# A change to a kernel

A Trainium2 kernel in raw Bass. Each change is traced through the code before it is run; then its result is given, and at the end why.

## The kernel

This version passes the check below. Parts that the changes do not touch are left out, as marked.

~~~python
import concourse.bass as bass
from concourse import mybir
from contextlib import ExitStack
def sandwich_kernel(nc, x, ln_gb, w_pairs, qk_bias, bv, w0, b0, router_t, down_t, up_r, out, xnt_dram, sums_dram):
    fp32, fp32r, bf16 = mybir.dt.float32, mybir.dt.float32r, mybir.dt.bfloat16
    ALU = mybir.AluOpType
    ACT = mybir.ActivationFunctionType
    AX = mybir.AxisListType
    P = 128
    T, E = x.shape
    B = 4
    S = T // B
    QB = S // P
    HD = w0.shape[0]
    D = 64
    PAIRS = HD // P
    N = B * PAIRS
    STEPS = 2 * QB
    HALF = S // 2
    HB = QB // 2
    EXPERTS = router_t.shape[1]
    RANK = P // EXPERTS
    EPS = 1e-5
    SCALE = D ** -0.5
    MASKED = -1e30
    TURNS = [[(c, min(4, QB - k // 2 - c)) for c in range(0, QB - k // 2, 4)] for k in range(STEPS)]
    TURN0 = [sum(len(t) for t in TURNS[:k]) for k in range(STEPS)]
    NTURN = sum(len(t) for t in TURNS)
    EVACS = NTURN // 2
    EVACS0 = TURN0[STEPS // 2] // 2
    W_DMAS, STACK_DMAS = 4, 6
    A_LINKS, B_LINKS = 9, 21
    ctx = ExitStack()
    with ctx:
        def sb(name, shape, dt=fp32):
            return ctx.enter_context(nc.sbuf_tensor(name, shape, dt))
        def ps(name, shape, dt=fp32):
            return ctx.enter_context(nc.psum_tensor(name, shape, dt))
        def sem(name):
            return ctx.enter_context(nc.semaphore(name))
# ... lines 41 to 56 left out
        q_raw = sb("q_raw", [P, S])
        k_raw = sb("k_raw", [P, S])
        q_low = sb("q_low", [P, S], fp32r)
        stacks = [sb(f"stacks{i}", [P, 6, S], fp32r) for i in range(2)]
        QA, QBS, KHA, KHB, KLA, KLB = range(6)
# ... lines 62 to 70 left out
        o_raw = sb("o_raw", [P, S])
        o_norm = sb("o_norm", [P, S])
# ... lines 73 to 77 left out
        y_a = sb("y_a", [P, QB, E])
        z_a = sb("z_a", [P, QB, E])
        zt_a = sb("zt_a", [P, S])
# ... lines 81 to 98 left out
        s_xnt = sem("s_xnt")
        s_xnt_out = sem("s_xnt_out")
# ... lines 101 to 122 left out
        s_q_out = sem("s_q_out")
        s_k_out = sem("s_k_out")
        s_q_high = sem("s_q_high")
        s_k_high = sem("s_k_high")
        s_cut = sem("s_cut")
        s_q_cut = sem("s_q_cut")
        s_k_cut = sem("s_k_cut")
        s_stack = sem("s_stack")
        s_v = sem("s_v")
        s_v_out = sem("s_v_out")
# ... lines 133 to 138 left out
        s_o_out = sem("s_o_out")
        s_inv = sem("s_inv")
        s_inv_out = sem("s_inv_out")
        s_inv_row = sem("s_inv_row")
        s_norm = sem("s_norm")
        s_w0p = sem("s_w0p")
        s_acc = sem("s_acc")
        block = ctx.enter_context(nc.Block())
        def pairs(eng, body):
            def sided(c, after, before):
                for i in range(4):
                    body(c * PAIRS + 1 + i, (1 + i) % 2, False, False, (i, c, after, before))
            def plain(c, count):
                with eng.Fori(0, count) as t:
                    body(c * PAIRS + t * 2 + 5, 1, False, False, None)
                    body(c * PAIRS + t * 2 + 6, 0, False, False, None)
            body(0, 0, True, False, None)
            sided(0, False, True)
            plain(0, (PAIRS - 4) // 2)
            with eng.Fori(1, B - 1) as c:
                sided(c, True, True)
                plain(c, (PAIRS - 4) // 2)
            sided(B - 1, True, False)
            plain(B - 1, (PAIRS - 6) // 2)
            body(N - 1, 1, False, True, None)
        def reach(eng, semaphore, count):
            if not (isinstance(count, int) and count == 0):
                eng.wait_ge(semaphore, count)
        @block.sync
        def _(sp):
            def load_x(dst, c, done):
                sp.dma_start(dst[:], x[bass.ds(c * S, S), :].rearrange("(t p) e -> p t e", p=P)).then_inc(done, 16)
            def load_weights(n, with_x=True):
                p, b, column = n % PAIRS, (n // PAIRS) * S, (n % PAIRS) * P
                sp.dma_start(wt[:].rearrange("p a c -> p (a c)"),
                             w_pairs[bass.ds(p, 1), :, :].rearrange("o p n -> (o p) n")).then_inc(s_w, 16)
                sp.dma_start(bias_col[:], qk_bias[bass.ds(p, 1), :, :].rearrange("o p n -> (o p) n")).then_inc(s_w, 16)
                sp.dma_start(bv_row[:], bv[0:1, bass.ds(column, P)].to_broadcast([P, P])).then_inc(s_w, 16)
                if with_x:
                    sp.dma_start(xnt[:], xnt_dram[:, bass.ds(b, S)]).then_inc(s_w, 16)
            def build_stacks(n, parity):
                st, q_lo = stacks[parity][:].bitcast(fp32), q_low[:].bitcast(fp32)
                sp.wait_ge(s_q_cut, n + 1)
                sp.dma_start(st[D:P, QA, :], q_lo[0:D, :]).then_inc(s_stack, 16)
                sp.dma_start(st[0:D, QBS, :], q_lo[D:P, :]).then_inc(s_stack, 16)
                sp.wait_ge(s_k_cut, n + 1)
                for k in (KHA, KLA):
                    sp.dma_start(st[D:P, k, :], st[0:D, k, :]).then_inc(s_stack, 16)
                for k in (KHB, KLB):
                    sp.dma_start(st[0:D, k, :], st[D:P, k, :]).then_inc(s_stack, 16)
            def spread_sums(g):
                sp.wait_ge(s_inv, g + 1)
                sp.dma_start(sums_dram.rearrange("h p i -> p h i"), inv_sums[:]).then_inc(s_inv_out, 16)
                sp.wait_ge(s_inv_out, 16 * (g + 1))
                for h in range(2):
                    sp.dma_start(inv_row[h * D:(h + 1) * D, :],
                                 sums_dram[h:h + 1, :, :].rearrange("o p i -> o (p i)").to_broadcast([D, S])
                                 ).then_inc(s_inv_row, 16)
            def store_xnt(c, src):
                sp.dma_start(xnt_dram[:, bass.ds(c * S, S)], src[:]).then_inc(s_xnt_out, 16)
            def store_result(c):
                sp.wait_ge(s_res, c + 1)
                sp.dma_start(out[bass.ds(c * S, S), :].rearrange("(t p) e -> p t e", p=P), res_b[:]).then_inc(s_out, 16)
# ... lines 202 to 208 left out
            build_stacks(0, 0)
            sp.wait_ge(s_v_out, 2)
            sp.wait_ge(s_k_out, 2)
            sp.wait_ge(s_xnt_out, 16)
            load_weights(1)
            def pair(g, parity, first, last, side):
                i, c, after, before = side or (None, 0, False, False)
                if i == 0 and after:
                    load_x(x_b, c - 1, s_xb)
                if i == 0 and before:
                    load_x(x_a, c + 1, s_xa)
                if i == 3 and before:
                    sp.wait_ge(s_xnt, 2 * c + 4)
                if not first:
                    spread_sums(g - 1)
                if i == 3 and before:
                    store_xnt(c + 1, zt_a)
                if i == 3 and after:
                    store_result(c - 1)
                if not last:
                    build_stacks(g + 1, 1 - parity)
                    sp.wait_ge(s_v_out, 2 * g + 4)
                    sp.wait_ge(s_k_out, 2 * g + 4)
                    load_weights((g + 2) % N)
                if i == 3 and before:
                    sp.wait_ge(s_xnt_out, 16 * (c + 2))
                if not first:
                    sp.wait_ge(s_acc, 2 * g)
                sp.dma_start(w0_sb[:], w0[bass.ds((g % PAIRS) * P, P), :]).then_inc(s_w0, 16)
            pairs(sp, pair)
            load_x(x_b, B - 1, s_xb)
            spread_sums(N - 1)
            store_result(B - 1)
# ... lines 242 to 244 left out
        def _(pool):
# ... lines 246 to 265 left out
            def inverse_roots(norm, c):
                made, done, count = (s_va, s_pa, c * 2 + 1 + norm) if norm < 2 else (s_vb, s_pb, c * 3 + norm - 1)
                pool.wait_ge(made, count)
                m = moments[norm]
                nc.gpsimd.tensor_tensor(m[:, 6, :], m[:, 5, :], minus_half[:], ALU.pow).then_inc(done, 1)
                pool.wait_ge(done, count)
            def start_acc(c):
                pool.wait_ge(s_z, c + 1)
                nc.gpsimd.tensor_tensor(acc[:, bass.ds(c * QB, QB), :], y_a[:],
                                        b0_row[:].unsqueeze(1).to_broadcast([P, QB, E]), ALU.add).then_inc(s_y, 1)
                pool.wait_ge(s_y, c + 1)
            def add_x(c):
                pool.wait_ge(s_xb, 16 * (c + 1))
                pool.wait_ge(s_r, c + 1)
                nc.gpsimd.tensor_tensor(x_b[:], x_b[:], res_b[:], ALU.add).then_inc(s_x1, 1)
                pool.wait_ge(s_x1, c + 1)
            def add_x1(c):
                pool.wait_ge(s_n3, c + 1)
                nc.gpsimd.tensor_tensor(res_b[:], res_b[:], x_b[:], ALU.add).then_inc(s_res, 1)
                pool.wait_ge(s_res, c + 1)
            inverse_roots(0, 0)
            inverse_roots(1, 0)
            start_acc(0)
            def low(dst, src, hi):
                return nc.gpsimd.tensor_tensor(dst, src, hi.bitcast(fp32), ALU.subtract)
            def cut_q(n, parity, first):
                st = stacks[parity]
                pool.wait_ge(s_q_high, n + 1)
                if not first:
                    pool.wait_ge(s_k_cut, n)
                    pool.wait_ge(s_stack, 16 * STACK_DMAS * n)
                low(q_low[0:D, :], q_raw[0:D, :], st[0:D, QA, :]).then_inc(s_cut, 1)
                pool.wait_ge(s_cut, 2 * n + 1)
                low(q_low[D:P, :], q_raw[D:P, :], st[D:P, QBS, :]).then_inc(s_q_cut, 1)
            def cut_k(n, parity):
                st = stacks[parity]
                if isinstance(n, int) and n <= 1:
                    pool.wait_ge(s_q_cut, n + 1)
                else:
                    reach(pool, s_norm, 2 * (n - 1))
                pool.wait_ge(s_k_high, n + 1)
                low(st[0:D, KLA, :], k_raw[0:D, :], st[0:D, KHA, :]).then_inc(s_cut, 1)
                pool.wait_ge(s_cut, 2 * n + 2)
                low(st[D:P, KLB, :], k_raw[D:P, :], st[D:P, KHB, :]).then_inc(s_k_cut, 1)
            def normalise(g, before, count):
                inv = inv_row[:].rearrange("p (q i) -> p i q", i=QB)
                pool.wait_ge(before, count)
                pool.wait_ge(s_inv_row, 32 * (g + 1))
                reach(pool, s_w0p, 2 * g)
                for half in range(2):
                    pool.wait_ge(s_o_out, 2 * g + 1 + half)
                    if half:
                        pool.wait_ge(s_norm, 2 * g + 1)
                    q = slice(half * HALF, (half + 1) * HALF)
                    nc.gpsimd.tensor_tensor(o_norm[:, q].rearrange("p (i q) -> p i q", q=P),
                                            o_raw[:, q].rearrange("p (i q) -> p i q", q=P),
                                            inv[:, half * HB:(half + 1) * HB, :], ALU.mult).then_inc(s_norm, 1)
            cut_q(0, 0, True)
            cut_k(0, 0)
            def pair(g, parity, first, last, side):
                i, c, after, before = side or (None, 0, False, False)
                if not last:
                    if i == 2 and before:
                        pool.wait_ge(s_k_cut, g + 1)
                        inverse_roots(1, c + 1)
                    cut_q(g + 1, 1 - parity, False)
                if (i == 0 and after) or (i in (1, 2) and before):
                    pool.wait_ge(s_q_cut, g + 2)
                if i == 0 and after:
                    inverse_roots(2, c - 1)
                    add_x(c - 1)
                if i == 1 and before:
                    inverse_roots(0, c + 1)
                if i == 2 and before:
                    start_acc(c + 1)
                if not first:
                    normalise(g - 1, *((s_k_cut, N) if last else (s_q_cut, g + 2)))
                if not last:
                    cut_k(g + 1, 1 - parity)
                if i in (0, 2) and after:
                    pool.wait_ge(s_k_cut, g + 2)
                    if i == 0:
                        inverse_roots(3, c - 1)
                    else:
                        inverse_roots(4, c - 1)
                        add_x1(c - 1)
            pairs(pool, pair)
            normalise(N - 1, s_norm, 2 * (N - 1))
            pool.wait_ge(s_norm, 2 * N)
            inverse_roots(2, B - 1)
            add_x(B - 1)
# ... lines 357 to 360 left out
        def _(pe):
            def turn_four(src, a):
                for j in range(4):
                    last = nc.tensor.transpose(pp[:, j * P:(j + 1) * P], src[:, 4 * a + j, :], ident[:])
                return last
# ... lines 366 to 394 left out
            def project(n, part):
                if part == 0:
                    pe.wait_ge(s_w, 16 * W_DMAS * (n + 1) - 16)
                c = part % 2
                nc.tensor.matmul(pp[:], wt[:, part // 2, :], xnt[:, c * HALF:(c + 1) * HALF],
                                 start=True, stop=True).then_inc(s_qk, 1)
            def project_v(n, c):
                for j in range(4):
                    t = 4 * c + j
                    last = nc.tensor.matmul(pp[:, j * P:(j + 1) * P], xnt[:, t * P:(t + 1) * P], wt[:, 2, :],
                                            start=True, stop=True)
                last.then_inc(s_v, 1)
# ... lines 407 to 420 left out
            def turn(g, k):
                pe.wait_ge(s_exp, STEPS * g + k + 1)
                for n, (c0, m) in enumerate(TURNS[k]):
                    t = TURN0[k] + n
                    if t >= 2 or not (isinstance(g, int) and g == 0):
                        pe.wait_ge((s_ta, s_td)[t % 2], EVACS * g + t // 2)
                    for j in range(m):
                        last = nc.tensor.transpose(tp[t % 2][:, j * P:(j + 1) * P],
                                                   probs[k % 2][:, (c0 + j) * P:(c0 + j + 1) * P], ident[:])
                    last.then_inc(s_turn, 1)
            def outputs(g, parity, half, blocks):
                for j in blocks:
                    w = min(HB, j + 1 - half * HB) * P
                    for h in range(2):
                        src = (turned0 if half == 0 else turned1)[:, h, j - half * HB, 0:w]
                        last = nc.tensor.matmul(po[h * D:(h + 1) * D, 0:w], v_sb[parity][:, j, h * D:(h + 1) * D],
                                                src, start=(j == QB - 1), stop=(j == half * HB))
                if j == half * HB:
                    last.then_inc((s_pv0, s_pv1)[half], 1)
            def project_out(g, c):
                pe.wait_ge(s_norm, 2 * g + 1 + c)
                if c == 0:
                    pe.wait_ge(s_w0, 16 * (g + 1))
                for j in range(4):
                    t = 4 * c + j
                    last = nc.tensor.matmul(pp[:, j * P:(j + 1) * P], o_norm[:, t * P:(t + 1) * P], w0_sb[:],
                                            start=True, stop=True)
                last.then_inc(s_w0p, 1)
            project(0, 0)
            pe.wait_ge(s_q_out, 1)
            project(0, 1)
            pe.wait_ge(s_q_out, 2)
            project(0, 2)
            pe.wait_ge(s_k_out, 1)
            project(0, 3)
            pe.wait_ge(s_k_out, 2)
            project_v(0, 0)
            pe.wait_ge(s_v_out, 1)
            project_v(0, 1)
            AFTER = {1: {2: (turn_u, 0), 4: (turn_u, 1), 6: (logits,), 9: (project_down, 0), 11: (project_down, 1),
                         12: (project_up, 0), 13: (project_up, 1)}}
            BEFORE = {2: {4: (turn_z, 0), 6: (turn_z, 1)}}
            def pair(g, parity, first, last, side):
                n = g + 1
                i, c, after, before = side or (None, 0, False, False)
                busy = []
                def pp_after(semaphore, count):
                    if busy:
                        pe.wait_ge(*busy.pop())
                    else:
                        reach(pe, semaphore, count)
                before_step = {2: (s_q_out, 2 * n + 2), 4: (s_k_out, 2 * n + 1), 6: (s_k_out, 2 * n + 2),
                               9: (s_v_out, 2 * n + 2), 11: (s_acc, 2 * g - 1), 12: (s_acc, 2 * g - 1),
                               13: (s_acc, 2 * g - 1)}
                for k in range(STEPS):
                    if k == 0:
                        pe.wait_ge(s_stack, 16 * STACK_DMAS * (g + 1))
                    if k > 1 or not first:
                        pe.wait_ge(s_exp, STEPS * g + k - 1)
                    scores(g, parity, k)
                    if k == 0 and not last:
                        pp_after(*((s_v_out, 2) if first else (s_acc, 2 * (g - 1))))
                        project(n, 0)
                    if k == 1 and not last:
                        pp_after(s_q_out, 2 * n + 1)
                        project(n, 1)
                    if k == 2 and not first:
                        pe.wait_ge(s_ta, EVACS * g)
                        pe.wait_ge(s_td, EVACS * g)
                        pe.wait_ge(s_o_out, 2 * g - 1)
                        outputs(g - 1, 1 - parity, 1, (7,))
                    if k == 3 and not last:
                        pp_after(s_q_out, 2 * n + 2)
                        project(n, 2)
                    if k == 4 and not first:
                        outputs(g - 1, 1 - parity, 1, (6,))
                    if k == 5 and not last:
                        pp_after(s_k_out, 2 * n + 1)
                        project(n, 3)
                    if k == 6 and not first:
                        outputs(g - 1, 1 - parity, 1, (5, 4))
                    if k == 7 and not last:
                        pp_after(s_k_out, 2 * n + 2)
                        project_v(n, 0)
                    if k == 8 and not last:
                        pp_after(s_v_out, 2 * n + 1)
                        project_v(n, 1)
                    if k == 9:
                        pe.wait_ge(s_ta, EVACS * g + EVACS0)
                        pe.wait_ge(s_td, EVACS * g + EVACS0)
                        if not first:
                            pe.wait_ge(s_o_out, 2 * g)
                        outputs(g, parity, 0, (7,))
                    if k == 10 and not first:
                        pp_after(s_v_out, 2 * (g + 1) if last else 2 * n + 2)
                        project_out(g - 1, 0)
                    if 11 <= k <= 13:
                        outputs(g, parity, 0, (17 - k,))
                    if k == 14:
                        outputs(g, parity, 0, (3, 2, 1, 0))
                    if k == 15 and not first:
                        pp_after(s_acc, 2 * (g - 1) + 1)
                        project_out(g - 1, 1)
                    for wanted, table, b in ((after, AFTER, c - 1), (before, BEFORE, c + 1)):
                        if wanted and k in table.get(i, {}):
                            use, *part = table[i][k]
                            pp_after(*before_step[k])
                            busy.append(use(b, *part))
                    if k:
                        turn(g, k - 1)
                    elif not first:
                        turn(g - 1, STEPS - 1)
# ... lines 533 to 536 left out
            pe.wait_ge(s_td, EVACS * N)
            pe.wait_ge(s_o_out, 2 * g + 1)
            outputs(g, 1, 1, (7, 6, 5, 4))
            pe.wait_ge(s_acc, 2 * g)
            project_out(g, 0)
            pe.wait_ge(s_acc, 2 * g + 1)
# ... lines 543 to 552 left out
        def _(act):
            act.wait_ge(s_small, 16 * 5)
            def take_z(c, a, dst):
                act.wait_ge(s_zt, c * 2 + a + 1)
                nc.scalar.activation(dst[:, a * 512:(a + 1) * 512], pp[:], ACT.Identity,
                                     bias=ln_col[:, 1:2], scale=ln_col[:, 0:1]).then_inc(s_xnt, 1)
            def take_u(c, a):
                act.wait_ge(s_ut, c * 2 + a + 1)
                nc.scalar.copy(u_t[:, a * 512:(a + 1) * 512], pp[:]).then_inc(s_ut_out, 1)
            def spread_first(c):
                act.wait_ge(s_ut_out, c * 2 + 1)
                nc.scalar.copy(first_tok[:], u_t[:, 0:1].to_broadcast([P, P])).then_inc(s_first, 1)
            def exp_logits(c):
                act.wait_ge(s_lm, c + 1)
                nc.scalar.activation(gate[:, 2, :], gate[:, 0, :], ACT.Exp, bias=gate[:, 1, 0:1]).then_inc(s_ge, 1)
            def take_down(c, a):
                act.wait_ge(s_gate, c + 1)
                act.wait_ge(s_down, c * 2 + a + 1)
                nc.scalar.activation(dg_t[:, a * 512:(a + 1) * 512], pp[:], ACT.Copy,
                                     scale=gate[:, 7, 0:1]).then_inc(s_dg, 1)
            take_z(0, 0, xnt)
            take_z(0, 1, xnt)
            def take_k(n, c, wait):
                act.wait_ge(s_qk, 4 * n + 3 + c)
                if wait:
                    act.wait_ge(s_k_cut, n)
                nc.scalar.activation(k_raw[:, c * HALF:(c + 1) * HALF], pp[:], ACT.Identity,
                                     bias=bias_col[:, 1:2]).then_inc(s_k_out, 1)
            def take_o(g, half):
                act.wait_ge((s_pv0, s_pv1)[half], g + 1)
                if not (isinstance(g, int) and g == 0):
                    act.wait_ge(s_norm, 2 * (g - 1) + 1 + half)
                nc.scalar.copy(o_raw[:, half * HALF:(half + 1) * HALF], po[:]).then_inc(s_o_out, 1)
            def take_turn(g, k):
                i, h = k // 2, k % 2
                for n, (c0, m) in enumerate(TURNS[k]):
                    t = TURN0[k] + n
                    if t % 2:
                        continue
                    reach(act, s_pv0 if i < HB else s_pv1, g)
                    act.wait_ge(s_turn, NTURN * g + t + 1)
                    dst, at = (turned0, 0) if i < HB else (turned1, HB)
                    nc.scalar.copy(dst[:, h, i + c0 - at:i + c0 - at + m, (i - at) * P:(i - at + 1) * P],
                                   tp[0][:, 0:m * P].rearrange("p (j q) -> p j q", q=P)).then_inc(s_ta, 1)
            act.wait_ge(s_w, 16 * W_DMAS - 16)
            take_k(0, 0, False)
            take_k(0, 1, False)
            AFTER = {1: {2: lambda b: (take_u(b, 0), spread_first(b)), 4: lambda b: take_u(b, 1),
                         7: exp_logits, 9: lambda b: take_down(b, 0), 11: lambda b: take_down(b, 1)}}
            BEFORE = {2: {4: lambda b: take_z(b, 0, zt_a), 6: lambda b: take_z(b, 1, zt_a)}}
            def pair(g, parity, first, last, side):
                stage, c, after, before = side or (None, 0, False, False)
                for k in range(STEPS):
                    i, h = k // 2, k % 2
                    width = (QB - i) * P
                    act.wait_ge(s_max, STEPS * g + k + 1)
                    if k == 0 and not first:
                        act.wait_ge(s_inv, g)
                    nc.scalar.activation(probs[k % 2][:, 0:width], sc[k % 2][:, 0:width], ACT.Exp,
                                         bias=neg_max[:, k:k + 1],
                                         accum_out=sums[parity][:, h, i:i + 1]).then_inc(s_exp, 1)
                    if k == 3 and not last:
                        take_k(g + 1, 0, True)
                    if k == 5 and not last:
                        take_k(g + 1, 1, True)
                    if k == 6 and not first:
                        take_o(g - 1, 1)
                    if k == 14:
                        take_o(g, 0)
                    for wanted, table, b in ((after, AFTER, c - 1), (before, BEFORE, c + 1)):
                        if wanted and k in table.get(stage, {}):
                            table[stage][k](b)
                    if k:
                        take_turn(g, k - 1)
                    elif not first:
                        take_turn(g - 1, STEPS - 1)
# ... lines 629 to 639 left out
        def _(dve):
# ... lines 641 to 646 left out
            def chain_of(norm):
                return s_da if norm < 2 else s_db
            def norm_stats(norm, src, c, a):
                for t in range(4 * a, 4 * a + 4):
                    last = nc.vector.bn_stats(stats[norm][:, t, :], src[:, t, :])
                if a:
                    link(last, chain_of(norm), c)
            def norm_moments(norm, c):
                m, by = moments[norm], chain_of(norm)
                me, qe, mo, qo = (stats[norm][:, :, a:a + 1].rearrange("p t o -> p (t o)") for a in (1, 2, 4, 5))
                nc.vector.tensor_tensor(m[:, 0, :], me, mo, ALU.add)
                nc.vector.tensor_tensor(m[:, 1, :], me, mo, ALU.subtract)
                link(nc.vector.tensor_tensor(m[:, 2, :], qe, qo, ALU.add), by, c)
                nc.vector.tensor_scalar(m[:, 3, :], m[:, 0, :], 0.5, None, ALU.mult)
                link(nc.vector.tensor_tensor(m[:, 4, :], m[:, 1, :], m[:, 1, :], ALU.mult), by, c)
                link(nc.vector.scalar_tensor_tensor(out=m[:, 4, :], in0=m[:, 4, :], scalar=E / 4,
                                                    in1=m[:, 2, :], op0=ALU.mult, op1=ALU.add), by, c)
                nc.vector.tensor_scalar(m[:, 5, :], m[:, 4, :], 1.0 / E, EPS, ALU.mult,
                                        ALU.add).then_inc(s_va if norm < 2 else s_vb, 1)
# ... lines 666 to 672 left out
            def acc_of(c):
                return acc[:, bass.ds(c * QB, QB), :]
            def a1_stats(c, a):
                if a == 0:
                    dve.wait_ge(s_xa, 16 * (c + 1))
                norm_stats(0, x_a, c, a)
            def a1_apply(c):
                link(norm_apply(0, y_a, x_a, c), s_da, c)
            def a2_apply(c):
                norm_apply(1, z_a, y_a, c).then_inc(s_z, 1)
            def b1_apply(c):
                norm_apply(2, res_b, acc_of(c), c).then_inc(s_r, 1)
            def b2_stats(c, a):
                if a == 0:
                    dve.wait_ge(s_x1, c + 1)
                norm_stats(3, x_b, c, a)
            def b2_apply(c):
                norm_apply(3, u_b, x_b, c).then_inc(s_u, 1)
# ... lines 691 to 713 left out
            def take_up(c, a):
                dve.wait_ge(s_up, c * 2 + a + 1)
                f = u_b[:, 4 * a:4 * a + 4, :]
                nc.vector.tensor_tensor(f, pp[:].rearrange("p (j e) -> p j e", e=E), f, ALU.add).then_inc(s_f, 1)
            def b3_stats(c, a):
                dve.wait_ge(s_f, c * 2 + a + 1)
                norm_stats(4, u_b, c, a)
            def b3_apply(c):
                norm_apply(4, res_b, u_b, c).then_inc(s_n3, 1)
            AFTER = {0: {0: lambda b: norm_stats(2, acc_of(b), b, 0), 1: lambda b: norm_stats(2, acc_of(b), b, 1),
                         3: lambda b: norm_moments(2, b), 5: b1_apply,
                         9: lambda b: b2_stats(b, 0), 10: lambda b: b2_stats(b, 1), 11: lambda b: norm_moments(3, b),
                         14: b2_apply},
                     1: {6: take_logits, 7: rank_logits, 8: make_gate, 12: lambda b: take_up(b, 0),
                         13: lambda b: take_up(b, 1)},
                     2: {8: lambda b: b3_stats(b, 0), 9: lambda b: b3_stats(b, 1), 10: lambda b: norm_moments(4, b),
                         13: b3_apply}}
            BEFORE = {1: {0: lambda b: a1_stats(b, 0), 1: lambda b: a1_stats(b, 1), 3: lambda b: norm_moments(0, b),
                          5: a1_apply, 14: lambda b: norm_stats(1, y_a, b, 0), 15: lambda b: norm_stats(1, y_a, b, 1)},
                      2: {0: lambda b: norm_moments(1, b), 3: a2_apply}}
            def in_turn(tables, c):
                for table in tables:
                    for step in sorted(table):
                        table[step](c)
            dve.wait_ge(s_small, 16 * 5)
            dve.wait_ge(s_const, 3)
            in_turn((BEFORE[1], BEFORE[2]), 0)
            def take_q(n, c, wait):
                dve.wait_ge(s_qk, 4 * n + 1 + c)
                if wait:
                    dve.wait_ge(s_q_cut, n)
                nc.vector.tensor_scalar(q_raw[:, c * HALF:(c + 1) * HALF], pp[:], bias_col[:, 0:1], SCALE,
                                        ALU.add, ALU.mult).then_inc(s_q_out, 1)
            def high_q(n, parity):
                dve.wait_ge(s_q_out, 2 * n + 2)
                nc.vector.tensor_copy(stacks[parity][0:D, QA, :], q_raw[0:D, :])
                nc.vector.tensor_copy(stacks[parity][D:P, QBS, :], q_raw[D:P, :]).then_inc(s_q_high, 1)
            def high_k(n, parity):
                dve.wait_ge(s_k_out, 2 * n + 2)
                nc.vector.tensor_copy(stacks[parity][0:D, KHA, :], k_raw[0:D, :])
                nc.vector.tensor_copy(stacks[parity][D:P, KHB, :], k_raw[D:P, :]).then_inc(s_k_high, 1)
            def take_v(n, parity, c, wait):
                dve.wait_ge(s_v, 2 * n + 1 + c)
                if wait:
                    reach(dve, s_pv1, n - 1)
                nc.vector.tensor_tensor(v_sb[parity][:, 4 * c:4 * c + 4, :],
                                        pp[:].rearrange("p (j d) -> p j d", d=P),
                                        bv_row[:].unsqueeze(1).to_broadcast([P, 4, P]), ALU.add).then_inc(s_v_out, 1)
            def take_turn(g, k):
                i, h = k // 2, k % 2
                for n, (c0, m) in enumerate(TURNS[k]):
                    t = TURN0[k] + n
                    if t % 2 == 0:
                        continue
                    reach(dve, s_pv0 if i < HB else s_pv1, g)
                    dve.wait_ge(s_turn, NTURN * g + t + 1)
                    dst, at = (turned0, 0) if i < HB else (turned1, HB)
                    nc.vector.tensor_copy(dst[:, h, i + c0 - at:i + c0 - at + m, (i - at) * P:(i - at + 1) * P],
                                          tp[1][:, 0:m * P].rearrange("p (j q) -> p j q", q=P)).then_inc(s_td, 1)
            def invert_sums(g, parity):
                dve.wait_ge(s_exp, STEPS * (g + 1))
                reach(dve, s_inv_out, 16 * g)
                reach(dve, s_norm, 2 * g)
                nc.vector.reciprocal(inv_sums[:], sums[parity][:]).then_inc(s_inv, 1)
            def add_out(g, c):
                dve.wait_ge(s_w0p, 2 * g + 1 + c)
                reach(dve, s_acc, 2 * g)
                a = acc[:].rearrange("p t e -> p (t e)")[:, bass.ds((g // PAIRS) * (QB * E) + c * 512, 512)]
                nc.vector.tensor_tensor(a, pp[:], a, ALU.add).then_inc(s_acc, 1)
            dve.wait_ge(s_w, 16 * W_DMAS - 16)
            take_q(0, 0, False)
            take_q(0, 1, False)
            high_q(0, 0)
            high_k(0, 0)
            take_v(0, 0, 0, False)
            take_v(0, 0, 1, False)
            def pair(g, parity, first, last, side):
                stage, c, after, before = side or (None, 0, False, False)
                for k in range(STEPS):
                    i, h = k // 2, k % 2
                    width = (QB - i) * P
                    dve.wait_ge(s_score, STEPS * g + k + 1)
                    nc.vector.tensor_reduce(neg_max[:, k:k + 1], sc[k % 2][:, 0:width], AX.X, ALU.max,
                                            negate=True).then_inc(s_max, 1)
                    if k == 0 and not first:
                        invert_sums(g - 1, 1 - parity)
                    if k < 2 and not last:
                        take_q(g + 1, k, True)
                    if k == 2 and not last:
                        high_q(g + 1, 1 - parity)
                    if k == 6 and not last:
                        high_k(g + 1, 1 - parity)
                    if k in (7, 8) and not last:
                        take_v(g + 1, 1 - parity, k - 7, not first)
                    if k == 10 and not first:
                        add_out(g - 1, 0)
                    if k == 15 and not first:
                        add_out(g - 1, 1)
                    for wanted, table, b in ((after, AFTER, c - 1), (before, BEFORE, c + 1)):
                        if wanted and k in table.get(stage, {}):
                            table[stage][k](b)
                    if k:
                        take_turn(g, k - 1)
                    elif not first:
                        take_turn(g - 1, STEPS - 1)
            pairs(dve, pair)
            take_turn(N - 1, STEPS - 1)
            invert_sums(N - 1, 1)
            add_out(N - 1, 0)
            add_out(N - 1, 1)
            dve.wait_ge(s_acc, 2 * N)
            in_turn((AFTER[0], AFTER[1], AFTER[2]), B - 1)
def kernel(**inputs):
    import numpy as np
    import concourse.bacc as bacc
    from concourse import mybir as mb
    from concourse.bass_utils import run_bass_kernel_spmd as run
    def a(name):
        return np.asarray(inputs[name])
    x = a("L0_attn_x")
    pairs = a("L0_attn_wq").shape[1] // 128
    def by_pair(w):
        return w.reshape(w.shape[0], pairs, 128).transpose(1, 0, 2)
# ... lines 837 to 852 left out
    args = {n: nc.dram_tensor(n, v.shape, mb.dt.from_np(v.dtype), kind="ExternalInput").ap() for n, v in arrays.items()}
    out = nc.dram_tensor("out", arrays["x"].shape, f32, kind="ExternalOutput").ap()
    xnt = nc.dram_tensor("xnt_dram", (128, arrays["x"].shape[0]), f32).ap()
    sums = nc.dram_tensor("sums_dram", (2, 128, 8), f32).ap()
# ... lines 857 to 860 left out
~~~

## The check

Each version is built for the chip and then run in the instruction-level simulator with its race detector on. The run must end, and the outputs must be finite and agree with the reference within bounds. A version can fail by a data race, a semaphore race, a deadlock, NaN or inf, wrong values, a read of memory that it has not written, or a refusal by the build. The simulator fills memory that was never written with NaN and refuses most reads of bytes that still belong to an earlier tile.

## Change 1, to the kernel above

~~~diff
--- before.py
+++ after.py
@@ -217,24 +217,23 @@
                     load_x(x_b, c - 1, s_xb)
                 if i == 0 and before:
                     load_x(x_a, c + 1, s_xa)
-                if i == 3 and before:
-                    sp.wait_ge(s_xnt, 2 * c + 4)
                 if not first:
                     spread_sums(g - 1)
-                if i == 3 and before:
-                    store_xnt(c + 1, zt_a)
-                if i == 3 and after:
-                    store_result(c - 1)
                 if not last:
                     build_stacks(g + 1, 1 - parity)
                     sp.wait_ge(s_v_out, 2 * g + 4)
                     sp.wait_ge(s_k_out, 2 * g + 4)
                     load_weights((g + 2) % N)
-                if i == 3 and before:
-                    sp.wait_ge(s_xnt_out, 16 * (c + 2))
                 if not first:
                     sp.wait_ge(s_acc, 2 * g)
+                if i == 3 and before:
+                    sp.wait_ge(s_xnt, 2 * c + 4)
                 sp.dma_start(w0_sb[:], w0[bass.ds((g % PAIRS) * P, P), :]).then_inc(s_w0, 16)
+                if i == 3 and before:
+                    store_xnt(c + 1, zt_a)
+                    sp.wait_ge(s_xnt_out, 16 * (c + 2))
+                if i == 3 and after:
+                    store_result(c - 1)
             pairs(sp, pair)
             load_x(x_b, B - 1, s_xb)
             spread_sums(N - 1)
@@ -292,7 +291,10 @@
                 st = stacks[parity]
                 pool.wait_ge(s_q_high, n + 1)
                 if not first:
-                    pool.wait_ge(s_k_cut, n)
+                    if isinstance(n, int) and n == 1:
+                        pool.wait_ge(s_k_cut, 1)
+                    else:
+                        pool.wait_ge(s_norm, 2 * n - 3)
                     pool.wait_ge(s_stack, 16 * STACK_DMAS * n)
                 low(q_low[0:D, :], q_raw[0:D, :], st[0:D, QA, :]).then_inc(s_cut, 1)
                 pool.wait_ge(s_cut, 2 * n + 1)
@@ -307,30 +309,27 @@
                 low(st[0:D, KLA, :], k_raw[0:D, :], st[0:D, KHA, :]).then_inc(s_cut, 1)
                 pool.wait_ge(s_cut, 2 * n + 2)
                 low(st[D:P, KLB, :], k_raw[D:P, :], st[D:P, KHB, :]).then_inc(s_k_cut, 1)
-            def normalise(g, before, count):
+            def normalise(g, half, before, count):
                 inv = inv_row[:].rearrange("p (q i) -> p i q", i=QB)
                 pool.wait_ge(before, count)
-                pool.wait_ge(s_inv_row, 32 * (g + 1))
+                if half == 0:
+                    pool.wait_ge(s_inv_row, 32 * (g + 1))
                 reach(pool, s_w0p, 2 * g)
-                for half in range(2):
-                    pool.wait_ge(s_o_out, 2 * g + 1 + half)
-                    if half:
-                        pool.wait_ge(s_norm, 2 * g + 1)
-                    q = slice(half * HALF, (half + 1) * HALF)
-                    nc.gpsimd.tensor_tensor(o_norm[:, q].rearrange("p (i q) -> p i q", q=P),
-                                            o_raw[:, q].rearrange("p (i q) -> p i q", q=P),
-                                            inv[:, half * HB:(half + 1) * HB, :], ALU.mult).then_inc(s_norm, 1)
+                pool.wait_ge(s_o_out, 2 * g + 1 + half)
+                q = slice(half * HALF, (half + 1) * HALF)
+                nc.gpsimd.tensor_tensor(o_norm[:, q].rearrange("p (i q) -> p i q", q=P),
+                                        o_raw[:, q].rearrange("p (i q) -> p i q", q=P),
+                                        inv[:, half * HB:(half + 1) * HB, :], ALU.mult).then_inc(s_norm, 1)
             cut_q(0, 0, True)
             cut_k(0, 0)
             def pair(g, parity, first, last, side):
                 i, c, after, before = side or (None, 0, False, False)
+                if not first:
+                    normalise(g - 1, 0, s_k_cut, N if last else g + 1)
                 if not last:
-                    if i == 2 and before:
-                        pool.wait_ge(s_k_cut, g + 1)
-                        inverse_roots(1, c + 1)
                     cut_q(g + 1, 1 - parity, False)
-                if (i == 0 and after) or (i in (1, 2) and before):
-                    pool.wait_ge(s_q_cut, g + 2)
+                    if side:
+                        pool.wait_ge(s_q_cut, g + 2)
                 if i == 0 and after:
                     inverse_roots(2, c - 1)
                     add_x(c - 1)
@@ -338,19 +337,24 @@
                     inverse_roots(0, c + 1)
                 if i == 2 and before:
                     start_acc(c + 1)
+                if i == 3 and after:
+                    inverse_roots(4, c - 1)
                 if not first:
-                    normalise(g - 1, *((s_k_cut, N) if last else (s_q_cut, g + 2)))
+                    normalise(g - 1, 1, *((s_norm, 2 * g - 1) if last else (s_q_cut, g + 2)))
+                if i == 3 and after:
+                    pool.wait_ge(s_norm, 2 * g)
+                    add_x1(c - 1)
                 if not last:
                     cut_k(g + 1, 1 - parity)
-                if i in (0, 2) and after:
-                    pool.wait_ge(s_k_cut, g + 2)
-                    if i == 0:
-                        inverse_roots(3, c - 1)
-                    else:
-                        inverse_roots(4, c - 1)
-                        add_x1(c - 1)
+                    if i in (0, 1):
+                        pool.wait_ge(s_k_cut, g + 2)
+                if i == 0 and after:
+                    inverse_roots(3, c - 1)
+                if i == 1 and before:
+                    inverse_roots(1, c + 1)
             pairs(pool, pair)
-            normalise(N - 1, s_norm, 2 * (N - 1))
+            normalise(N - 1, 0, s_norm, 2 * N - 2)
+            normalise(N - 1, 1, s_norm, 2 * N - 1)
             pool.wait_ge(s_norm, 2 * N)
             inverse_roots(2, B - 1)
             add_x(B - 1)
@@ -457,21 +461,15 @@
             project_v(0, 0)
             pe.wait_ge(s_v_out, 1)
             project_v(0, 1)
-            AFTER = {1: {2: (turn_u, 0), 4: (turn_u, 1), 6: (logits,), 9: (project_down, 0), 11: (project_down, 1),
-                         12: (project_up, 0), 13: (project_up, 1)}}
-            BEFORE = {2: {4: (turn_z, 0), 6: (turn_z, 1)}}
+            AFTER = {1: {10: (turn_u, 0), 11: (turn_u, 1), 12: (logits,)},
+                     2: {10: (project_down, 0), 11: (project_down, 1), 12: (project_up, 0), 13: (project_up, 1)}}
+            BEFORE = {3: {10: (turn_z, 0), 11: (turn_z, 1)}}
             def pair(g, parity, first, last, side):
                 n = g + 1
                 i, c, after, before = side or (None, 0, False, False)
                 busy = []
                 def pp_after(semaphore, count):
-                    if busy:
-                        pe.wait_ge(*busy.pop())
-                    else:
-                        reach(pe, semaphore, count)
-                before_step = {2: (s_q_out, 2 * n + 2), 4: (s_k_out, 2 * n + 1), 6: (s_k_out, 2 * n + 2),
-                               9: (s_v_out, 2 * n + 2), 11: (s_acc, 2 * g - 1), 12: (s_acc, 2 * g - 1),
-                               13: (s_acc, 2 * g - 1)}
+                    reach(pe, semaphore, count)
                 for k in range(STEPS):
                     if k == 0:
                         pe.wait_ge(s_stack, 16 * STACK_DMAS * (g + 1))
@@ -481,51 +479,48 @@
                     if k == 0 and not last:
                         pp_after(*((s_v_out, 2) if first else (s_acc, 2 * (g - 1))))
                         project(n, 0)
-                    if k == 1 and not last:
-                        pp_after(s_q_out, 2 * n + 1)
-                        project(n, 1)
-                    if k == 2 and not first:
+                    if k == 1 and not first:
                         pe.wait_ge(s_ta, EVACS * g)
                         pe.wait_ge(s_td, EVACS * g)
                         pe.wait_ge(s_o_out, 2 * g - 1)
                         outputs(g - 1, 1 - parity, 1, (7,))
+                    if k == 2 and not last:
+                        pp_after(s_q_out, 2 * n + 1)
+                        project(n, 1)
                     if k == 3 and not last:
                         pp_after(s_q_out, 2 * n + 2)
                         project(n, 2)
                     if k == 4 and not first:
-                        outputs(g - 1, 1 - parity, 1, (6,))
+                        pp_after(*((s_acc, 2 * (g - 1)) if last else (s_k_out, 2 * n + 1)))
+                        project_out(g - 1, 0)
                     if k == 5 and not last:
-                        pp_after(s_k_out, 2 * n + 1)
+                        pp_after(*((s_k_out, 2 * n + 1) if first else (s_acc, 2 * g - 1)))
                         project(n, 3)
                     if k == 6 and not first:
-                        outputs(g - 1, 1 - parity, 1, (5, 4))
+                        outputs(g - 1, 1 - parity, 1, (6, 5, 4))
                     if k == 7 and not last:
                         pp_after(s_k_out, 2 * n + 2)
                         project_v(n, 0)
                     if k == 8 and not last:
                         pp_after(s_v_out, 2 * n + 1)
                         project_v(n, 1)
-                    if k == 9:
+                    if k == 9 and not first:
+                        pp_after(*((s_acc, 2 * g - 1) if last else (s_v_out, 2 * n + 2)))
+                        project_out(g - 1, 1)
+                    if k == 10:
                         pe.wait_ge(s_ta, EVACS * g + EVACS0)
                         pe.wait_ge(s_td, EVACS * g + EVACS0)
                         if not first:
                             pe.wait_ge(s_o_out, 2 * g)
-                        outputs(g, parity, 0, (7,))
-                    if k == 10 and not first:
-                        pp_after(s_v_out, 2 * (g + 1) if last else 2 * n + 2)
-                        project_out(g - 1, 0)
-                    if 11 <= k <= 13:
-                        outputs(g, parity, 0, (17 - k,))
-                    if k == 14:
-                        outputs(g, parity, 0, (3, 2, 1, 0))
-                    if k == 15 and not first:
-                        pp_after(s_acc, 2 * (g - 1) + 1)
-                        project_out(g - 1, 1)
+                    if k >= 10:
+                        outputs(g, parity, 0, {10: (7,), 11: (6,), 12: (5,), 13: (4,), 14: (3, 2), 15: (1, 0)}[k])
                     for wanted, table, b in ((after, AFTER, c - 1), (before, BEFORE, c + 1)):
                         if wanted and k in table.get(i, {}):
                             use, *part = table[i][k]
-                            pp_after(*before_step[k])
+                            pp_after(*(busy.pop() if busy else (s_acc, 2 * g)))
                             busy.append(use(b, *part))
+                    if k == STEPS - 1 and busy:
+                        pp_after(*busy.pop())
                     if k:
                         turn(g, k - 1)
                     elif not first:
@@ -597,27 +592,27 @@
             act.wait_ge(s_w, 16 * W_DMAS - 16)
             take_k(0, 0, False)
             take_k(0, 1, False)
-            AFTER = {1: {2: lambda b: (take_u(b, 0), spread_first(b)), 4: lambda b: take_u(b, 1),
-                         7: exp_logits, 9: lambda b: take_down(b, 0), 11: lambda b: take_down(b, 1)}}
-            BEFORE = {2: {4: lambda b: take_z(b, 0, zt_a), 6: lambda b: take_z(b, 1, zt_a)}}
+            AFTER = {1: {10: lambda b: (take_u(b, 0), spread_first(b)), 11: lambda b: take_u(b, 1), 14: exp_logits},
+                     2: {10: lambda b: take_down(b, 0), 11: lambda b: take_down(b, 1)}}
+            BEFORE = {3: {10: lambda b: take_z(b, 0, zt_a), 11: lambda b: take_z(b, 1, zt_a)}}
             def pair(g, parity, first, last, side):
                 stage, c, after, before = side or (None, 0, False, False)
                 for k in range(STEPS):
                     i, h = k // 2, k % 2
                     width = (QB - i) * P
+                    if k == 3 and not last:
+                        take_k(g + 1, 0, True)
+                    if k == 5 and not last:
+                        take_k(g + 1, 1, True)
                     act.wait_ge(s_max, STEPS * g + k + 1)
                     if k == 0 and not first:
                         act.wait_ge(s_inv, g)
                     nc.scalar.activation(probs[k % 2][:, 0:width], sc[k % 2][:, 0:width], ACT.Exp,
                                          bias=neg_max[:, k:k + 1],
                                          accum_out=sums[parity][:, h, i:i + 1]).then_inc(s_exp, 1)
-                    if k == 3 and not last:
-                        take_k(g + 1, 0, True)
-                    if k == 5 and not last:
-                        take_k(g + 1, 1, True)
                     if k == 6 and not first:
                         take_o(g - 1, 1)
-                    if k == 14:
+                    if k == 15:
                         take_o(g, 0)
                     for wanted, table, b in ((after, AFTER, c - 1), (before, BEFORE, c + 1)):
                         if wanted and k in table.get(stage, {}):
@@ -724,13 +719,14 @@
                          3: lambda b: norm_moments(2, b), 5: b1_apply,
                          9: lambda b: b2_stats(b, 0), 10: lambda b: b2_stats(b, 1), 11: lambda b: norm_moments(3, b),
                          14: b2_apply},
-                     1: {6: take_logits, 7: rank_logits, 8: make_gate, 12: lambda b: take_up(b, 0),
-                         13: lambda b: take_up(b, 1)},
-                     2: {8: lambda b: b3_stats(b, 0), 9: lambda b: b3_stats(b, 1), 10: lambda b: norm_moments(4, b),
-                         13: b3_apply}}
+                     1: {12: take_logits, 13: rank_logits, 15: make_gate},
+                     2: {12: lambda b: take_up(b, 0), 13: lambda b: take_up(b, 1)},
+                     3: {0: lambda b: b3_stats(b, 0), 1: lambda b: b3_stats(b, 1), 3: lambda b: norm_moments(4, b),
+                         7: b3_apply}}
             BEFORE = {1: {0: lambda b: a1_stats(b, 0), 1: lambda b: a1_stats(b, 1), 3: lambda b: norm_moments(0, b),
-                          5: a1_apply, 14: lambda b: norm_stats(1, y_a, b, 0), 15: lambda b: norm_stats(1, y_a, b, 1)},
-                      2: {0: lambda b: norm_moments(1, b), 3: a2_apply}}
+                          5: a1_apply, 9: lambda b: norm_stats(1, y_a, b, 0), 10: lambda b: norm_stats(1, y_a, b, 1),
+                          11: lambda b: norm_moments(1, b)},
+                      2: {3: a2_apply}}
             def in_turn(tables, c):
                 for table in tables:
                     for step in sorted(table):
@@ -744,14 +740,17 @@
                     dve.wait_ge(s_q_cut, n)
                 nc.vector.tensor_scalar(q_raw[:, c * HALF:(c + 1) * HALF], pp[:], bias_col[:, 0:1], SCALE,
                                         ALU.add, ALU.mult).then_inc(s_q_out, 1)
-            def high_q(n, parity):
-                dve.wait_ge(s_q_out, 2 * n + 2)
-                nc.vector.tensor_copy(stacks[parity][0:D, QA, :], q_raw[0:D, :])
-                nc.vector.tensor_copy(stacks[parity][D:P, QBS, :], q_raw[D:P, :]).then_inc(s_q_high, 1)
-            def high_k(n, parity):
-                dve.wait_ge(s_k_out, 2 * n + 2)
-                nc.vector.tensor_copy(stacks[parity][0:D, KHA, :], k_raw[0:D, :])
-                nc.vector.tensor_copy(stacks[parity][D:P, KHB, :], k_raw[D:P, :]).then_inc(s_k_high, 1)
+            def high(n, parity, raw, a, b, out, done, c):
+                dve.wait_ge(out, 2 * n + 1 + c)
+                q = slice(c * HALF, (c + 1) * HALF)
+                nc.vector.tensor_copy(stacks[parity][0:D, a, q], raw[0:D, q])
+                last = nc.vector.tensor_copy(stacks[parity][D:P, b, q], raw[D:P, q])
+                if c:
+                    last.then_inc(done, 1)
+            def high_q(n, parity, c):
+                high(n, parity, q_raw, QA, QBS, s_q_out, s_q_high, c)
+            def high_k(n, parity, c):
+                high(n, parity, k_raw, KHA, KHB, s_k_out, s_k_high, c)
             def take_v(n, parity, c, wait):
                 dve.wait_ge(s_v, 2 * n + 1 + c)
                 if wait:
@@ -783,8 +782,10 @@
             dve.wait_ge(s_w, 16 * W_DMAS - 16)
             take_q(0, 0, False)
             take_q(0, 1, False)
-            high_q(0, 0)
-            high_k(0, 0)
+            for c in range(2):
+                high_q(0, 0, c)
+            for c in range(2):
+                high_k(0, 0, c)
             take_v(0, 0, 0, False)
             take_v(0, 0, 1, False)
             def pair(g, parity, first, last, side):
@@ -797,25 +798,24 @@
                                             negate=True).then_inc(s_max, 1)
                     if k == 0 and not first:
                         invert_sums(g - 1, 1 - parity)
-                    if k < 2 and not last:
-                        take_q(g + 1, k, True)
-                    if k == 2 and not last:
-                        high_q(g + 1, 1 - parity)
-                    if k == 6 and not last:
-                        high_k(g + 1, 1 - parity)
+                        take_turn(g - 1, STEPS - 1)
+                    if k in (0, 2) and not last:
+                        take_q(g + 1, k // 2, True)
+                    if k == 4 and not first:
+                        add_out(g - 1, 0)
                     if k in (7, 8) and not last:
                         take_v(g + 1, 1 - parity, k - 7, not first)
-                    if k == 10 and not first:
-                        add_out(g - 1, 0)
-                    if k == 15 and not first:
+                    if k == 9 and not first:
                         add_out(g - 1, 1)
+                    if k:
+                        take_turn(g, k - 1)
+                    if k in (1, 3) and not last:
+                        high_q(g + 1, 1 - parity, k // 2)
+                    if k in (5, 6) and not last:
+                        high_k(g + 1, 1 - parity, k - 5)
                     for wanted, table, b in ((after, AFTER, c - 1), (before, BEFORE, c + 1)):
                         if wanted and k in table.get(stage, {}):
                             table[stage][k](b)
-                    if k:
-                        take_turn(g, k - 1)
-                    elif not first:
-                        take_turn(g - 1, STEPS - 1)
             pairs(dve, pair)
             take_turn(N - 1, STEPS - 1)
             invert_sums(N - 1, 1)
~~~

### Trace

1. Hunks in order.
 - SP pair: the `s_xnt` wait, `store_xnt`, `store_result` and `s_xnt_out` wait move to the end, around the `w0_sb` DMA.
 - Pool `cut_q`: its wait becomes `s_norm, 2 * n - 3` (`s_k_cut, 1` for n = 1).
 - Pool `normalise`: split by half (`o_norm`, `o_raw`, `inv_row`).
 - Pool pair and tail: half 0 goes first; `inverse_roots(4)`/`add_x1` move to side 3 and `inverse_roots(1)` to side 1.
 - PE: `AFTER`/`BEFORE` tables move to steps 10–13 and sides 1–3; `before_step` goes; `project`, `project_out` and `outputs` are rescheduled (PSUM `pp`, `po`).
 - ACT: tables move; `take_k` goes before the Exp; `take_o(g, 0)` goes to step 15.
 - DVE tables: `AFTER` gains a key 3; `norm_moments(1)` moves to side 1.
 - DVE `high`: split into column halves of `stacks`.
 - DVE pair: `take_q`, `add_out`, `take_turn` and `high_*` are reordered.

2. SP hunk. Does the later `w0_sb` load starve anyone? `project_out(g)` runs in pair g+1 step 4 and waits `s_w0, 16 * (g + 1)`. SP in pair g first waits `s_acc, 2 * g` (DVE step 9) and on side 3 `s_xnt, 2 * c + 4` (ACT steps 10 and 11). Both belong to pair g and need nothing SP still owes in pair g. `zt_a` is next rewritten one chunk later, after SP's `s_xnt_out` wait has flowed through `s_inv_row`, `s_norm` and PE. `store_xnt` now follows `load_weights((g + 2) % N)`. With g = c·PAIRS+4 that load reaches the new chunk only if PAIRS = 6; PAIRS comes from the unprinted size of `w0`, so this remains a small open point.

3. Pool `cut_q`. Is `cut_k(n-1)` still finished first? For g = 1, n = 2 the wait is `s_norm` ≥ 1, set by `normalise(0, 0)`, which itself waited `s_k_cut` ≥ 2, so both earlier cuts are complete. For n = 1 the direct wait on `s_k_cut, 1` remains. `s_cut` still climbs 2n+1, 2n+2 in order, and `cut_k(n)` waits `s_norm, 2(n-1)`, whose `normalise(g-1, 1)` waited `s_q_cut, g + 2`.

4. `normalise` halves. Half 1 drops its own `s_norm` wait, but `cut_q(g+1)` has waited `s_norm, 2g-1`, and the last pair passes `(s_norm, 2 * g - 1)` explicitly. `inv_row` is overwritten after `invert_sums` waits `reach(dve, s_norm, 2 * g)`, thus after both halves. The tail passes 2N−2 then 2N−1, which matches.

5. Does half 0 at the start of pair g block Pool for ever? It needs `s_inv_row` 32g, from SP's `spread_sums(g - 1)`, which needs `s_inv` g from DVE step 0; and `s_o_out` 2g−1, from ACT step 15 of pair g−1. None of these needs Pool's later `cut_q(g+1)`. PE step 4 `project_out(g-1, 0)` then gets `s_norm` 2g−1.

6. Pool sides in a middle trip. Side 1: `inverse_roots(0)` needs DVE step 3, where `high_q` half 1 precedes the table call, so `cut_q` has already been fed. `inverse_roots(1)` needs step 11, after `cut_k(g+1)` and both halves. Side 0: `add_x` needs `b1_apply` at step 5, and `inverse_roots(3)` needs step 11. Side 3: `inverse_roots(4)` needs step 3 and `add_x1` needs `b3_apply` at step 7. Before it, `take_v` at step 7 needs `s_v`, hence `s_k_out` 2n+2 from ACT step 5, whose `s_k_cut` wait is only for the older g+1. No cycle appears in the loop.

7. PE `pp` sequence, pair g not first or last:
 - step 0: project, released by `s_q_out` 2n+1;
 - step 2: project, released by 2n+2;
 - step 3: project, released by `s_k_out` 2n+1;
 - step 4: `project_out`, released by `s_acc` 2g−1;
 - step 5: project, released by `s_k_out` 2n+2;
 - step 7: `project_v`, released by `s_v_out` 2n+1;
 - step 8: `project_v`, released by 2n+2;
 - step 9: `project_out`, released by `s_acc` 2g.

 Table uses begin at step 10 with `(s_acc, 2 * g)`, and any leftover `busy` is drained at step 15. The pairs first = 0 and last = N−1 take the alternative conditions, and those match too. The bodies of `turn_u`, `logits` and the projections are left out.

8. `po` and `turned`: half 1 of g−1 runs in steps 1, 4-free, 6, but step 4 no longer holds `outputs`; corrected, it runs at steps 1 and 6. `take_o(g-1, 1)` follows at ACT step 6, and half 0 at step 10 waits `s_o_out, 2 * g`. With QB = 8 there are NTURN = 24, EVACS = 12 and EVACS0 = 8, so `s_ta` and `s_td` ≥ 12g+8 together mean the turns of steps 0–7 are evacuated, the last at step 8. ACT `take_o(g, 0)` at step 15 meets PE's `(1, 0)` blocks at step 15.

9. ACT `take_k` before Exp at step 3: it needs `project(n, 2)` at PE step 3, which waits `s_q_out` 2n+2 from DVE step 2. PE step 4 alone waits for the held Exp's predecessors. That is acyclic.

10. DVE `high`: half 0 at step 1 waits `s_q_out` 2n+1 and half 1 at step 3 waits 2n+2. The increment is on the last copy, and the Trainium skill gives VectorE a strict FIFO queue. `stacks[1 - parity]` was last read by scores of g−1, which precede `s_score` of pair g.

11. DVE tables outside the loop. What does the tail run for chunk B−1? The changed table reads `2: {12: take_up, 13: take_up}` and `3: {0: b3_stats ..., 3: norm_moments(4, b), 7: b3_apply}` in effect. The unchanged closing line is `in_turn((AFTER[0], AFTER[1], AFTER[2]), B - 1)`. The last diff hunk ends at `invert_sums(N - 1, 1)`, so this call gets no key 3, and it is the final printed line of the DVE block.

12. Counting: `pairs` calls side 3 with `after` for c = 1, 2 and c = 3, giving `b3_apply` on b = 0, 1, 2. `s_n3` therefore ends at 3. Before the change, `AFTER[2]` held `b3_apply`, so the tail supplied the fourth. The front call `in_turn((BEFORE[1], BEFORE[2]), 0)` is still complete, since `norm_moments(1)` sits at step 11 of side 1.

13. Consequence: SP ends with `store_result(B - 1)`, which does `sp.wait_ge(s_res, c + 1)` = 4. In the printed code `s_res` is raised by `add_x1`, which first does `pool.wait_ge(s_n3, c + 1)` = 4. `inverse_roots(4, 3)` would likewise wait `s_vb` ≥ 3·3+3 = 12, while norm 4 of chunk 3 never reaches `norm_moments`, leaving 11. The Pool tail lines are left out, but no increment of `s_n3` besides `b3_apply` is printed. Pool and SP stop there.

14. Weighing: the hang at the end occurs on every schedule, as the missing stage is a count, not a timing matter. The PAIRS = 6 ordering is only a possibility. The forecast is a deadlock in the epilogue of the last chunk.

Verdict before the run: it deadlocks (chance of passing: 3 in 100).

### Result

The version deadlocked.

~~~text
DeadlockException: Deadlock detected!
simulate(): machine quiescent with 6 timeline(s) still parked — deadlock:
  The program has branches, so an instruction said to be still to come may never run.
  Core 0: PL is stuck at I-1507 (TensorTensor, kernel.py:269): s_vb (Sem107) is 11 and must be >= 12. Everything found on this core that adds to it has run; DVE I-13201 (TensorScalarPtr, kernel.py:659) is the last in program order.
  Core 0: SP is stuck at I-765 (DMACopy, kernel.py:201): s_res (Sem131) is 3 and must be >= 4. PL I-1510 (TensorTensor, kernel.py:283) would add 1, but comes 2 instructions after I-1507, where PL is stuck.
  Core 0: ACT is stuck at I-13247 (EventSemaphore, just after kernel.py:566): barrier_Pool_Activation_PE_DVE_SP_release (Sem97) is 0 and must be >= 1. PL I-13256 (EventSemaphore) would add 4, but comes 6 instructions after I-1507, where PL is stuck.
  Core 0: DVE is stuck at I-13251 (EventSemaphore, just after kernel.py:712): barrier_Pool_Activation_PE_DVE_SP_release (Sem97) is 0 and must be >= 1. PL I-13256 (EventSemaphore) would add 4, but comes 6 instructions after I-1507, where PL is stuck.
  Core 0: PE is stuck at I-13249 (EventSemaphore, just after kernel.py:391): barrier_Pool_Activation_PE_DVE_SP_release (Sem97) is 0 and must be >= 1. PL I-13256 (EventSemaphore) would add 4, but comes 6 instructions after I-1507, where PL is stuck.
~~~

## Trying a fix

Steps 11 to 13 found it. Pool's `inverse_roots(4, 3)` (line 269) sees `s_vb` at 11 of 12, and SP's `store_result` sees `s_res` at 3 of 4. The DVE tail must also run `AFTER[3]`. The message counts six timelines but names five.

~~~diff
--- before.py
+++ after.py
@@ -823,5 +823,5 @@
             add_out(N - 1, 1)
             dve.wait_ge(s_acc, 2 * N)
-            in_turn((AFTER[0], AFTER[1], AFTER[2]), B - 1)
+            in_turn((AFTER[0], AFTER[1], AFTER[2], AFTER[3]), B - 1)
 def kernel(**inputs):
     import numpy as np
~~~

With key 3 in the tail, `norm_moments(4, 3)` raises `s_vb` to 12 and `b3_apply` raises `s_n3` to 4, so `add_x1(3)` and `store_result(3)` can run. `b3_stats` still waits `s_f` after both `take_up` calls. ACT and PE had already reached the closing barrier, and their `AFTER` tables have no key 3, so their tails need nothing more. What remains is a race or wrong values that the deadlock hid, for instance around `res_b`; that seems unlikely, since the three earlier chunks ran the same stages. Chance of passing: 88 in 100.

The patched version passed the check.

The pass confirms that the tail lacked only the `AFTER[3]` stages; the patched version was not run on a chip. It cures the fault: the last chunk's missing work now runs, after the same waits as in the other chunks, and no overlap or part of the change is given up. The race around `res_b` that the forecast allowed for did not show in this run. No other printed closing call lists the table's keys. The try leans on the end of the Pool tail and the body of `norm_apply`, which are not printed; the message does place the add to `s_res` (line 283) after the stuck instruction on Pool.

## Why change 1 failed

A wait for a count can end only if the increments that run bring the semaphore to that count; this rule comes from the code. Before the change, `AFTER[2]` held `b3_stats`, `norm_moments(4, b)` and `b3_apply`, so the closing call that lists keys 0 to 2 covered the last chunk. A chip (not run) would hang too, because no instruction supplies the missing increments.

The trace in hindsight. Steps 11 to 13 decided it, and the message and the patched version bear them out. Step 8 corrects its own slip about step 4.

Step 13 names both Pool stops; the message shows that `inverse_roots(4, 3)` comes first, ahead of `add_x1`.

The doubt in step 2, that `load_weights` reads the new chunk before `store_xnt` if PAIRS = 6, rests on an unprinted shape. The patched version keeps that order and passed, so it did no harm for this check's PAIRS. Steps 4 to 10 found no cycle and no race, in line with the patched version, though the bodies of `turn_u` and `logits` (step 7) and the end of the Pool tail (step 13) are not printed.

One detail of step 9 is false: PE step 4 is not alone in waiting for the held Exp's predecessors, and it does not wait for them only. PE step 3 already waits for the Exp of step 1 before `scores` and for that of step 2 in `turn(g, 2)`, and `turn(g, 3)` in PE step 4 waits for the held Exp of step 3 itself. The conclusion stands, because `project(n, 2)` comes before those turns and waits for no Exp that `take_k` holds back.

To carry over. When a stage moves to another key of a schedule table, check that every unrolled call which lists the keys by hand and has to run that stage, such as an epilogue for the last chunk, includes the key, and count the increments that the last chunk's waits need.
